# A change to a kernel

A Trainium2 kernel in Tile. Each change is traced through the code before it is run; then its result is given, and at the end why.

## The inputs

From the reference program:

~~~python
kernel_name = 'mk_conv_attn_hybrid_d2_conv_nchw256_99c4c0'
~~~

The reference program's inputs, by name, type and shape:

~~~text
x: float32 [2, 256, 48, 48]
L0_conv_Wq: float32 [256, 256]
L0_conv_bq: float32 [256]
L0_conv_Wk: float32 [256, 256]
L0_conv_bk: float32 [256]
L0_conv_Wv: float32 [256, 256]
L0_conv_bv: float32 [256]
L0_conv_Wp: float32 [64, 2]
L0_conv_bp: float32 [64]
L0_conv_Wfc: float32 [2304, 256]
L0_conv_w1: float32 [256, 1, 3, 3]
L0_conv_w2: float32 [256, 1, 3, 3]
L0_conv_rate1: float32 []
L0_conv_rate2: float32 []
L1_attn_W_in: float32 [1160, 256]
L1_attn_conv_w: float32 [640, 4]
L1_attn_conv_b: float32 [640]
L1_attn_dt_bias: float32 [8]
L1_attn_A_log: float32 [8]
L1_attn_Dp: float32 [8]
L1_attn_gnorm_w: float32 [512]
L1_attn_norm_w: float32 [256]
L1_attn_W_out: float32 [256, 512]
L1_ffn_Wg: float32 [256, 8]
L1_ffn_bg: float32 [8]
L1_ffn_W1: float32 [8, 256, 1024]
L1_ffn_b1: float32 [8, 1024]
L1_ffn_W2: float32 [8, 1024, 256]
L1_ffn_b2: float32 [8, 256]
~~~

## The kernel

This version passes the check below. Parts that the changes do not touch are left out, as marked.

~~~python
from contextlib import ExitStack
import numpy as np
import concourse.bass as bass
import concourse.tile as tile
from concourse import mybir
from concourse._compat import with_exitstack
F32 = mybir.dt.float32
I32 = mybir.dt.int32
AF = mybir.ActivationFunctionType
ALU = mybir.AluOpType
AX = mybir.AxisListType
P = 128
B, C, H, W = 2, 256, 48, 48
N = H * W
NH = C // P
HD = 64
PAD = 3
QR, QC = 8, 16
NRB, NCB = H // QR, W // QC
NKEY = (QR + 2 * PAD) * (QC + 2 * PAD)
NEG = -3.0e38
DI, DS, SH = 512, 64, 8
NK = DI // P
CONV = DI + 2 * DS
NM = CONV // P
TB = QR * W
NJ = TB // P
NBLK = N // TB
E, HID = 8, 1024
NHC = HID // P
# ... lines 31 to 34 left out
RW = C + 4
BIG = 2 * P
KBIG, KSML = NT // BIG, NT // P
EARLY = -((-2 * N + E * (BIG - 1)) // BIG)
NBIG = -((-2 * NT + E * (BIG - 1)) // BIG)
# ... lines 40 to 49 stand in the diff
    for _use in _uses.split():
        BANKS[_use] = _uses.split()[0], _n
def _columns(*parts):
    d, n = {}, 0
    for name, k in parts:
# ... lines 55 to 57 left out
_VEC, NVEC = _columns(
    ("bq", NH), ("bk", NH), ("bv", NH), ("bp", 1), ("wp", 2), ("w1", NH * 9), ("w2", NH * 9), ("norm_w", NH),
    ("gnorm_w", NK), ("conv_w", NM * 4), ("conv_b", NM), ("Dp", NK),
)
_ROW, NROW = _columns(("dt_bias", SH), ("A_log", SH), ("bg", E), ("rate1", 1), ("rate2", 1))
_CST, NCST = _columns(
    ("ident", P), ("le", P), ("lt", P), ("group", P), ("lin", W), ("rank", E), ("tri", E * E), ("base", E),
    ("eid", E), ("kbig", E * KBIG), ("ksml", E * KSML), ("iota", NBIG), ("tok", NJ),
)
def bcast(ap, axis, shape):
# ... lines 68 to 100 stand in the diff
        self.ctx, self.tc, self.nc = ctx, tc, tc.nc
        self.ins, self.out = ins, out
    def pool(self, name, bufs, ctx=None, **kw):
        return (ctx or self.ctx).enter_context(self.tc.tile_pool(name=name, bufs=bufs, **kw))
    def bank(self, use):
        tag, n = BANKS[use]
        return self.ps.tile([P, 512], F32, tag=tag, name=tag, bufs=n)
    def setup(self):
        nc, ins = self.nc, self.ins
        self.ps = self.pool("ps", 1, space=bass.MemoryType.PSUM)
# ... lines 111 to 114 left out
        nc.sync.dma_start(cst, ins["cst"])
        vec = const.tile([P, NVEC], F32, name="vec")
        nc.sync.dma_start(vec, ins["vec"])
        row = const.tile([P, NROW], F32, name="row")
        nc.sync.dma_start(row, ins["row"].to_broadcast([P, NROW]))
        self.c = {k: cst[:, a:b] for k, (a, b) in _CST.items()}
        self.v = {k: vec[:, a:b] for k, (a, b) in _VEC.items()}
        self.r = {k: row[:, a:b] for k, (a, b) in _ROW.items()}
# ... lines 123 to 126 left out
        nc.vector.memset(self.ones, 1.0)
    def rsqrt(self, out, in_, eps, scale=1.0):
        nc = self.nc
        k = in_.shape[-1]
# ... lines 131 to 139 stand in the diff
            k = piece.shape[0]
            self.nc.tensor.transpose(ps[: piece.shape[-1], n : n + k], piece, self.ident[:k, :k])
            n += k
    def layer0_setup(self, ctx):
        nc, ins, v, r = self.nc, self.ins, self.v, self.r
        wts = self.pool("l0w", 1, ctx)
        w = {}
        for k in ("Wq", "Wk", "Wv"):
            w[k] = wts.tile([P, NH, C], F32, name=k)
            nc.sync.dma_start(w[k], ins[k].rearrange("(h p) o -> p h o", p=P))
        new = lambda name, shape: wts.tile(shape, F32, name=name)
        bq8, bkp, rbv = (new(k, [P, NH]) for k in ("bq8", "bkp", "rbv"))
# ... lines 152 to 154 left out
        w2r = new("w2r", [P, NH * 9])
        nc.vector.tensor_scalar(w2r, v["w2"], r["rate2"], None, ALU.mult)
        pec, per = new("pec", [P, W]), new("per", [P, H])
        nc.vector.tensor_scalar(pec, self.c["lin"], v["wp"][:, 0:1], None, ALU.mult)
        nc.vector.tensor_scalar(per, self.c["lin"], v["wp"][:, 1:2], None, ALU.mult)
        if PE_TAPS:
            diag = new("diag", [P, NH, PE_TAPS, P])
            for h in range(NH):
                for i, k in enumerate(TAPS[:PE_TAPS]):
                    nc.gpsimd.tensor_scalar(diag[:, h, i, :], self.ident, v["w1"][:, 9 * h + k : 9 * h + k + 1], None, ALU.mult)
            w["diag"] = diag
        self.l0 = dict(w, bq8=bq8, bkp=bkp, rbv=rbv, w2r=w2r, pec=pec, per=per)
# ... lines 167 to 172 stand in the diff
        for h in range(NH):
            x = xn[:, h, :]
            nc.sync.dma_start(x, self.ins["x"][b, h * P : (h + 1) * P, :])
            st = self.small.tile([P, 6, 6], F32, tag="gst", name="gst", bufs=2)
            for i in range(6):
                nc.vector.bn_stats(st[:, i, :], x[:, i * 384 : (i + 1) * 384])
            mv = self.small.tile([P, 2], F32, tag="gmv", name="gmv")
            nc.vector.bn_aggr(mv, st)
            ps = self.bank("keys")
            nc.tensor.matmul(ps[:, 0:1], lhsT=self.c["group"], rhs=mv[:, 0:1], start=True, stop=True)
            mean = self.small.tile([P, 1], F32, tag="gmean", name="gmean")
            nc.vector.tensor_copy(mean, ps[:, 0:1])
            d = self.small.tile([P, 1], F32, tag="gd", name="gd")
            nc.vector.tensor_sub(d, mv[:, 0:1], mean)
            vd = self.small.tile([P, 1], F32, tag="gvd", name="gvd")
            nc.vector.scalar_tensor_tensor(vd, d, d, mv[:, 1:2], ALU.mult, ALU.add)
            ps = self.bank("keys")
            nc.tensor.matmul(ps[:, 0:1], lhsT=self.c["group"], rhs=vd, start=True, stop=True)
            rstd = self.small.tile([P, 1], F32, tag="grstd", name="grstd")
            self.rsqrt(rstd, ps[:, 0:1], 1e-5)
            nc.vector.tensor_scalar(x, x, mean, rstd, ALU.subtract, ALU.mult)
            yield
        self.xn = xn
# ... lines 196 to 210 stand in the diff
        cols = slice(rb * TB, (rb + 1) * TB)
        val = self.att.tile([P, NJ, C], F32, tag="v", name="v", bufs=1)
        for j in range(NJ):
            ps = self.bank("keys")
            tok = slice(rb * TB + j * P, rb * TB + (j + 1) * P)
            self.project(ps[:, :C], lambda k: xn[:, k, tok], lambda k: l0["Wv"][:, k, :])
            nc.scalar.copy(val[:, j, :], ps[:, :C])
        nc.sync.dma_start(self.values[b][cols, :].rearrange("(j p) c -> p j c", p=P), val)
# ... lines 219 to 236 stand in the diff
        cols = slice(rb * TB, (rb + 1) * TB)
        for h in range(NH):
            ps = self.bank("keys")
            self.project(ps[:, :TB], lambda k: l0["Wq"][:, k, h * P : (h + 1) * P], lambda k: xn[:, k, cols])
            nc.scalar.activation(
                q[:, h].rearrange("p b (r c) -> p r b c", r=QR), ps[:, :TB].rearrange("p (r b c) -> p r b c", r=QR, b=NCB),
# ... lines 243 to 251 stand in the diff
            if PE_TAPS:
# ... lines 253 to 262 stand in the diff
                src, dst = grid(xn[:, h, :], H)[:, ri, ci], own[:, ro, co]
                w = self.v["w1"][:, 9 * h + k : 9 * h + k + 1]
                if i == 0 and PE_TAPS:
# ... lines 266 to 270 left out
                if i % 2 == 0:
                    yield
            nc.scalar.activation(own, own, AF.Relu)
# ... lines 274 to 279 stand in the diff
                x = grid(row["res"][:, h, :], QR)[:, ro, co]
                self.nc.vector.scalar_tensor_tensor(
                    x, row["hid"][:, h, ri.start - rb * QR + 1 : ri.stop - rb * QR + 1, ci], self.l0["w2r"][:, 9 * h + k : 9 * h + k + 1], x,
# ... lines 283 to 307 stand in the diff
                ps = self.bank("att")
                nc.tensor.matmul(
                    ps[:, :nkey], lhsT=row["q"][rows, h, cb, :],
                    rhs=key[rows, h, r0 - rb * QR + PAD : r1 - rb * QR + PAD, c0:c1], start=True, stop=True,
                )
                nc.vector.tensor_tensor_reduce(
                    prob[:, j, :nkey], ps[:, :nkey], mask[:, :nkey], 1.0, NEG, ALU.add, ALU.max, top[:, j : j + 1]
# ... lines 315 to 317 left out
            for j in range(2):
                nc.scalar.activation(
                    prob[:, j, :nkey], prob[:, j, :nkey], AF.Exp, bias=ntop[:, j : j + 1], accum_out=den[:, j : j + 1]
# ... lines 321 to 323 left out
            for j in range(2):
                nc.scalar.activation(prob[:, j, :nkey], prob[:, j, :nkey], AF.Copy, scale=rden[:, j : j + 1])
            yield
            pt = att.tile([P, 2, 3, P], F32, tag="pt", name="pt")
            for j in range(2):
                ps = self.bank("att")
                for i, (k0, nk) in enumerate(chunks):
                    nc.tensor.transpose(ps[:nk, i * P : (i + 1) * P], prob[:, j, k0 : k0 + nk], self.ident)
                nc.scalar.copy(pt[:step, j, : nch - 1, :].rearrange("p i q -> p (i q)"), ps[:step, : (nch - 1) * P])
                nc.scalar.copy(pt[:last, j, nch - 1, :], ps[:last, (nch - 1) * P : nch * P])
            yield
            po = self.bank("av")
            for i, (k0, nk) in enumerate(chunks):
                for j in range(2):
                    a = 2 * h + j
                    nc.tensor.matmul(
                        po[j * HD : (j + 1) * HD, :P], lhsT=val[:nk, i, a * HD : (a + 1) * HD], rhs=pt[:nk, j, i, :],
                        start=i == 0, stop=i == nch - 1,
                    )
            x = grid(row["res"][:, h, :], QR)[:, :, cb * QC : (cb + 1) * QC]
# ... lines 344 to 360 stand in the diff
                if 0 <= rb - 1 < NRB:
                    streams.append(self.layer0_queries(rb - 1, rows[b]))
                if rb == NRB and b + 1 < B:
                    streams[-1] = chain(streams[-1], self.group_norm(b + 1))
                if 0 <= rb < NRB:
# ... lines 366 to 373 stand in the diff
        new = lambda name, shape: wts.tile(shape, F32, name=name)
        win = new("win", [P, NH, DI + CONV])
        nc.sync.dma_start(win, ins["W_in"][:, : DI + CONV].rearrange("(h p) o -> p h o", p=P))
        wdg = new("wdg", [P, NH, SH + E])
        nc.sync.dma_start(wdg[:, :, :SH], ins["W_in"][:, DI + CONV :].rearrange("(h p) o -> p h o", p=P))
        nc.sync.dma_start(wdg[:, :, SH:], ins["Wg"].rearrange("(h p) o -> p h o", p=P))
        wout = new("wout", [P, NK, C + E])
        nc.sync.dma_start(wout[:, :, :C], ins["W_out"].rearrange("(h p) o -> p h o", p=P))
# ... lines 382 to 384 left out
        dph = new("dph", [P, NK])
        nc.vector.tensor_scalar(dph, v["Dp"], 0.5, None, ALU.mult)
        with ExitStack() as tmp:
            wo = self.pool("wo", 1, tmp).tile([P, NH, DI], F32, name="wo")
            nc.sync.dma_start(wo, ins["W_outT"].rearrange("(h p) o -> p h o", p=P))
            ps = self.bank("front")
            for k in range(NK):
                self.project(
                    ps[:, k * E : (k + 1) * E], lambda h: wo[:, h, k * P : (k + 1) * P], lambda h: wdg[:, h, SH:]
                )
            self.project(ps[:, NK * E : (NK + 1) * E], lambda h: self.ones, lambda h: wdg[:, h, SH:])
            nc.vector.tensor_copy(wout[:, :, C:], ps[:, : NK * E].rearrange("p (k e) -> p k e", k=NK))
            sg = new("sg", [P, E])
            nc.vector.tensor_copy(sg, ps[:, NK * E : (NK + 1) * E])
        for k in range(NH):
            for w in (win[:, k, :], wdg[:, k, :SH]):
                nc.gpsimd.tensor_scalar(w, w, v["norm_w"][:, k : k + 1], None, ALU.mult)
        for k in range(NK):
            w = wout[:, k, :]
            nc.gpsimd.tensor_scalar(w, w, v["gnorm_w"][:, k : k + 1], None, ALU.mult)
        states = [new(f"state{i}", [P, NK, P]) for i in range(2)]
        for s in states:
            nc.gpsimd.memset(s, 0.0)
# ... lines 408 to 413 stand in the diff
        tiny = lambda name, n=NJ: small.tile([P, n], F32, tag=name, name=name)
        x = self.res.tile([P, NH, TB], F32, tag="x", name="x", bufs=1)
        nc.sync.dma_start(x, self.x[b][blk])
        t = m.tile([P, NJ, C], F32, tag="t", name="t", bufs=1)
        st = small.tile([P, NJ, 6], F32, tag="lst", name="lst")
        mv = small.tile([P, NJ, 2], F32, tag="lmv", name="lmv")
        for j in range(NJ):
            ps = self.bank("front")
            self.transposes(ps, [x[:, h, j * P : (j + 1) * P] for h in range(NH)])
            nc.scalar.copy(t[:, j, :], ps[:, :C])
# ... lines 424 to 437 left out
        tr = m.tile([P, NJ, C], F32, tag="tr", name="tr", bufs=3)
# ... lines 439 to 445 left out
        xnt = m.tile([P, NH, 3 + TB], F32, tag="xnt", name="xnt", bufs=3)
        if blk == 0:
            nc.gpsimd.memset(xnt[:, :, 0:3], 0.0)
        else:
            nc.gpsimd.tensor_copy(xnt[:, :, 0:3], self.xnt[b][:, :, TB:])
        self.xnt[b] = xnt
        for k in range(NH):
            ps = self.bank("front")
            self.transposes(ps, [t[:, j, k * P : (k + 1) * P] for j in range(NJ)])
            nc.scalar.copy(xnt[:, k, 3:], ps[:, :TB])
        yield
        pd = self.bank("front")
        for j in range(NJ):
            cols = slice(3 + j * P, 3 + (j + 1) * P)
            self.project(pd[:, j * 16 : (j + 1) * 16], lambda k: xnt[:, k, cols], lambda k: wdg[:, k, :])
# ... lines 461 to 464 left out
        ga = small.tile([P, NJ, E], F32, tag="ga", name="ga", bufs=3)
# ... lines 466 to 470 left out
        ps = self.bank("front")
# ... lines 472 to 474 left out
        nc.scalar.copy(flat(sums), ps[:, : NJ * SH])
        nc.vector.tensor_scalar(flat(a), ps[:, : NJ * SH], -1.0, None, ALU.mult)
        ps = self.bank("front")
        nc.tensor.transpose(ps[: NJ * SH, :P], flat(a), self.ident)
        cum = small.tile([NJ * SH, P], F32, tag="cum", name="cum")
        nc.vector.tensor_copy(cum, ps[: NJ * SH, :P])
        g = b * NBLK + blk
# ... lines 482 to 487 stand in the diff
        wc = self.v["conv_w"]
        cc = m.tile([P, TB], F32, tag="cc", name="cc")
        for i in (NM - 1, *range(NM - 1)):
            ps = self.bank("xbc")
            self.project(ps[:, : 3 + TB], lambda k: win[:, k, DI + i * P : DI + (i + 1) * P], lambda k: xnt[:, k, :])
            nc.scalar.activation(
                xc[:, i, :], ps[:, 3 : 3 + TB], AF.Identity, bias=self.v["conv_b"][:, i : i + 1],
                scale=wc[:, 4 * i + 3 : 4 * i + 4],
            )
            for k in range(3):
# ... lines 498 to 504 stand in the diff
            if i == NM - 1:
                for k in range(2):
                    nc.sync.dma_start(cc[k * DS : (k + 1) * DS, :], xc[DS:P, NM - 1, :])
        rows = m.tile([P, NJ, RW], F32, tag="rows", name="rows")
        gl = small.tile([P, NJ, E], F32, tag="gl", name="gl", bufs=3)
        block.update(
            xc=xc, cc=cc, gl=gl, rows=rows, mv2=small.tile([P, NJ, 2], F32, tag="mv2", name="mv2"),
            rs2=small.tile([P, NJ], F32, tag="rs2", name="rs2"),
        )
        yield
    def softplus(self, x):
# ... lines 516 to 522 left out
        nc.vector.tensor_sub(c, e, c)
        nc.vector.reciprocal(e, w)
        nc.vector.tensor_mul(c, c, e)
# ... lines 526 to 531 stand in the diff
        n = blk * NJ + j
        cols = slice(j * P, (j + 1) * P)
        hp = lambda ap: ap.rearrange("p (s q) -> p s q", s=SH)
        kq = lambda ap: ap.rearrange("p (k q) -> p k q", k=NK)
        row = m.tile([P, SH, P], F32, tag="row", name="row")
        nc.sync.dma_start(
# ... lines 538 to 544 stand in the diff
        end = small.tile([P, NK], F32, tag="end", name="end")
        nc.gpsimd.tensor_copy(end, ec[:, :, P - 1])
        mt = row
        for s in range(SH):
            nc.scalar.activation(mt[:, s, :], row[:, s, :], AF.Relu, bias=sums[:, j, s : s + 1])
        nc.scalar.activation(mt, mt, AF.Exp, scale=-1.0)
# ... lines 551 to 564 stand in the diff
        nc.vector.tensor_tensor(mt, mt, bcast(gm, 1, [P, SH, P]), ALU.mult)
        if n > 0:
            m2 = ec
            nc.gpsimd.tensor_tensor(m2, bcast(cc[:, cols], 1, [P, NK, P]), ec, ALU.mult)
        yield
        ps = self.bank("scan")
        for k in range(NK):
            self.project(
# ... lines 573 to 575 left out
        z = m.tile([P, DI], F32, tag="z", name="z")
        nc.scalar.activation(z, ps, AF.Tanh, scale=0.5)
# ... lines 578 to 580 left out
        pst = self.bank("scan")
        for k in range(2):
            nc.tensor.matmul(
                pst[k * DS : (k + 1) * DS, :C], lhsT=btt, rhs=hp(xw)[:, k::2, :], start=True, stop=True
            )
        new = self.state[b] = m.tile([P, NK, DS], F32, tag="state", name="state")
# ... lines 587 to 589 left out
        else:
            nc.vector.tensor_tensor(new, old, bcast(end, 2, [P, NK, DS]), ALU.mult)
            nc.vector.tensor_add(new, pst, new)
        for k in range(2):
            rows = slice(k * DS, (k + 1) * DS)
            nc.scalar.activation(l1["states"][n % 2][rows, :, rows], new[rows], AF.Copy, scale=0.5)
        py = self.bank("py")
        for s in range(SH):
            nc.tensor.matmul(
                py[s % 2 * HD : (s % 2 + 1) * HD, s // 2 * P : (s // 2 + 1) * P],
                lhsT=xd[:, s * HD : (s + 1) * HD], rhs=mt[:, s, :], start=s < 2, stop=n == 0 and s >= SH - 2,
            )
        yield
        if n > 0:
            for k in range(NK):
                nc.tensor.matmul(
                    py[:, k * P : (k + 1) * P], lhsT=l1["states"][(n - 1) % 2][:, k, :], rhs=m2[:, k, :],
                    start=False, stop=k == NK - 1,
                )
        y = m.tile([P, DI], F32, tag="y", name="y")
        for k in range(NK):
            nc.vector.scalar_tensor_tensor(
                kq(y)[:, k], xc[:, k, cols], l1["dph"][:, k : k + 1], kq(py)[:, k], ALU.mult, ALU.add
# ... lines 613 to 616 left out
    def mamba_tail(self, j, block):
        nc, l1, small, m = self.nc, self.l1, self.small, self.m
        y, g = block["y", j], block["g"]
        sq = m.tile([P, DI], F32, tag="z", name="sq")
        nc.scalar.activation(sq, y, AF.Square)
        nc.gpsimd.tensor_add(sq[:, :C], sq[:, :C], sq[:, C:])
        nc.gpsimd.tensor_add(sq[:, :P], sq[:, :P], sq[:, P:C])
        yield
        ps = self.bank("tail")
        for k in range(NK):
            nc.tensor.matmul(
                ps[:, : C + E], lhsT=y[:, k * P : (k + 1) * P], rhs=l1["wout"][:, k, :], start=k == 0, stop=k == NK - 1
            )
        nc.tensor.matmul(ps[:, C + E : C + E + 1], lhsT=sq[:, :P], rhs=self.ones[:, 0:1], start=True, stop=True)
        rg = small.tile([P, 1], F32, tag="rg", name="rg")
        self.rsqrt(rg, ps[:, C + E : C + E + 1], 1e-5, 1.0 / DI)
        h = block["tr"][:, j, :]
        nc.vector.scalar_tensor_tensor(h, ps[:, :C], rg, h, ALU.mult, ALU.add)
        nc.vector.scalar_tensor_tensor(
            block["gl"][:, j, :], ps[:, C : C + E], rg, block["ga"][:, j, :], ALU.mult, ALU.add
        )
        yield
        t0 = g * TB + j * P
        put = nc.sync.dma_start(self.out[t0 : t0 + P, :], h)
        self.alone(put, "sums", "no tile adds to these tokens yet")
        self.firsts.append(put.ins)
        st = small.tile([P, 6], F32, tag="lst2", name="lst2")
        mv, rs = block["mv2"][:, j, :], block["rs2"][:, j : j + 1]
        nc.vector.bn_stats(st, h)
        nc.vector.bn_aggr(mv, st)
        self.rsqrt(rs, mv[:, 1:2], 1e-5)
        nc.vector.tensor_scalar(block["rows"][:, j, :C], h, mv[:, 0:1], rs, ALU.subtract, ALU.mult)
        if j == NJ - 1:
            yield
            shape = [P, NJ, E]
            dm = small.tile([P, NJ], F32, tag="dm", name="dm")
            nc.vector.tensor_sub(dm, block["mean"][:, :, 0], block["mv2"][:, :, 0])
            lg = small.tile(shape, F32, tag="lg", name="lg")
            nc.vector.tensor_tensor(lg, bcast(dm, 2, shape), bcast(l1["sg"], 1, shape), ALU.mult)
            nc.vector.tensor_add(lg, lg, block["gl"])
            nc.vector.tensor_tensor(lg, lg, bcast(block["rs2"], 2, shape), ALU.mult)
            nc.vector.tensor_tensor(lg, lg, bcast(self.r["bg"], 1, shape), ALU.add)
# ... lines 659 to 684 stand in the diff
        rank = bcast(self.c["rank"], 1, shape)
        def first_max(name, x):
            top = small.tile([P, NJ], F32, tag=f"top{name}", name="top")
# ... lines 688 to 696 left out
        rest = small.tile(shape, F32, tag="rest", name="rest")
        nc.vector.scalar_tensor_tensor(rest, oh1, NEG, lg, ALU.mult, ALU.add)
        top2, oh2, _ = first_max("2", rest)
        both = small.tile(shape, F32, tag="both", name="both")
        nc.vector.tensor_add(both, oh1, oh2)
        ps = self.bank("tail")
# ... lines 703 to 705 left out
        before = small.tile([P, NJ + 1, E], F32, tag="before", name="before")
        nc.vector.tensor_copy(before[:, 0, :], self.base)
        for j in range(NJ):
            nc.vector.tensor_add(before[:, j + 1, :], before[:, j, :], ps[:, (NJ + j) * E : (NJ + j + 1) * E])
        self.base = before[:, NJ, :]
        place = small.tile(shape, F32, tag="place", name="place")
        nc.vector.tensor_tensor(
            place, before[:, :NJ, :], ps[:, 0 : NJ * E].rearrange("p (j e) -> p j e", j=NJ), ALU.add
        )
        slot = small.tile([P, 2, NJ], F32, tag="slot", name="slot")
        for i, oh in enumerate((oh1, oh2)):
            nc.vector.tensor_tensor(oh, oh, place, ALU.mult)
            nc.vector.tensor_reduce(slot[:, i, :], oh, AX.X, ALU.add)
        index = small.tile([P, 2, NJ], I32, tag="index", name="index")
        nc.vector.tensor_copy(index, slot)
# ... lines 721 to 726 left out
        nc.vector.tensor_copy(rows[:, :, C], s)
        nc.vector.tensor_mul(rows[:, :, C + 1], e, s)
        nc.vector.tensor_copy(rows[:, :, C + 2], pick1)
        nc.vector.tensor_scalar(rows[:, :, C + 3], self.c["tok"], float(g * TB), None, ALU.add)
        for j in range(NJ):
            for i in range(2):
                put = nc.gpsimd.indirect_dma_start(
                    self.xs, bass.IndirectOffsetOnAxis(ap=index[:, i, j : j + 1], axis=0), rows[:, j, :], None
                )
                self.alone(put, "rows", "no two rows go to one place, and none to one that is being read")
                self.puts.append(put.ins)
    def experts_setup(self):
        nc = self.nc
        self.xs = self.dram.tile([PADR + P, RW], F32, name="xs")
        put = nc.sync.dma_start(self.xs[PADR : PADR + P, :], self.ins["pad"])
        self.alone(put, "rows", "apart from all other rows")
        self.pads = [put.ins]
        put = nc.sync.dma_start(self.out[NT : NT + P, :], self.ins["pad"][:, :C])
        self.alone(put, "sums", "apart from all tokens")
        self.base = self.c["base"]
        self.puts, self.firsts, self.last = [], [put.ins], None
        self.used = self.const.tile([P, E], F32, name="used")
        nc.vector.memset(self.used, 0.0)
    def alone(self, put, group, reason):
        self.tc.declare_no_dep(put.ins, group=group, reason=reason)
        self.tc.add_to_no_dep_group(group, put.ins)
    def after(self, put, group, members, reason):
        for i in members:
            self.tc.add_manual_dep(
                put.ins, i.name, mybir.DependencyInfo(mybir.DependencyClass.Sync, mybir.DependencyReason.DATA),
                reason=reason,
            )
        self.tc.declare_no_dep(put.ins, group=group, keep=members, reason=reason)
        self.tc.add_to_no_dep_group(group, put.ins)
    def tables(self, ctx, big, sml):
# ... lines 762 to 772 left out
        def before(name, n):
# ... lines 774 to 778 left out
        def tiles(name, n, rows, start, m, spare):
# ... lines 780 to 794 left out
            first = new(name + "first", [P, m])
# ... lines 796 to 799 left out
            step = new(name + "step", [P, m])
# ... lines 801 to 819 left out
        if sml:
            rest, start = new("rest", [P, E]), new("start2", [P, E])
# ... lines 822 to 839 left out
    def experts(self, items):
        nc, ins = self.nc, self.ins
        sp, wp, hp = nc.sync, self.ew, self.eh
        def load(table, i, nb):
# ... lines 844 to 852 left out
            self.after(get, "rows", waits, "the rows, put there without an order")
            with self.tc.issue_after(get.ins):
                v = sp.value_load(reg[0:1, 1, i : i + 1], min_val=0, max_val=(E - 1) * P)
                self.last = sp.dma_start(w, ins["We"][bass.ds(v, P), :]).ins
            return w, xg, rank[:, i : i + 1], nb
        def run(w, xg, rank, nb):
            n = nb * P
            w1 = w[:, : NH * HID].rearrange("p (k o) -> p k o", k=NH)
            w2 = w[:, NH * HID : NH * HID + NHC * C].rearrange("p (k o) -> p k o", k=NHC)
            b1 = w[:, NH * HID + NHC * C : NH * HID + NHC * C + NHC]
            b2 = w[:, EW - C :]
            xt = hp.tile([P, NH, BIG], F32, tag="xt", name="xt")
            ps = self.bank("att")
            for k in range(NH):
# ... lines 867 to 870 left out
            nc.vector.tensor_copy(xt[:, :, :n], ps[:, : NH * n].rearrange("p (k q) -> p k q", k=NH))
# ... lines 872 to 879 left out
            hid = hp.tile([P, NHC, BIG], F32, tag="hid", name="hid")
            for c in range(NHC):
                ps = self.bank("att")
                for k in range(NH):
                    nc.tensor.matmul(
                        ps[:, :n], lhsT=w1[:, k, c * P : (c + 1) * P], rhs=xt[:, k, :n],
                        start=k == 0, stop=k == NH - 1,
                    )
                nc.scalar.activation(hid[:, c, :n], ps[:, :n], AF.Gelu, bias=b1[:, c : c + 1])
# ... lines 889 to 891 left out
            for i in range(nb):
                po = self.bank("po")[:, :C]
                for c in range(NHC):
                    nc.tensor.matmul(
                        po, lhsT=hid[:, c, i * P : (i + 1) * P], rhs=w2[:, c, :], start=c == 0, stop=c == NHC - 1
                    )
                y = hp.tile([P, C], F32, tag="y", name="y", bufs=4)
# ... lines 899 to 903 left out
                self.after(put, "sums", waits, "the tokens themselves, and the sums of the tile before")
                self.firsts.append(put.ins)
                yield
        before = iter(())
        for i, item in enumerate(items):
            t = run(*load(*item))
            for _ in range(4):
                next(t)
                yield
            yield from before
            yield i
            before = t
        yield from before
    def run(self):
        self.setup()
        self.mamba_setup()
        self.experts_setup()
        self.x = [self.dram.tile([NBLK, P, NH, TB], F32, name=f"x{b}") for b in range(B)]
        self.res = self.pool("res", 4)
        with ExitStack() as l1:
            self.m = self.pool("m", 2, l1)
            mambas = [self.mamba_steps(b) for b in range(B)]
# ... lines 926 to 951 stand in the diff
            big, sml = self.tables(ffn, NBIG - EARLY, NSML)
            self.fill(ffn)
            n, order = NBIG - EARLY, []
# ... lines 955 to 961 stand in the diff
def _masks():
    def often(i, n, size, block):
        lo, hi = max(0, i * block - PAD), min(size, (i + 1) * block + PAD)
        m = np.zeros((block, hi - lo), np.float64)
        for q in range(block):
            for d in range(-PAD, PAD + 1):
# ... lines 968 to 971 left out
    out = np.zeros((9, P, NKEY), np.float32)
    for a, rb in enumerate((0, 1, NRB - 1)):
        for b, cb in enumerate((0, 1, NCB - 1)):
            r, c = often(rb, NRB, H, QR), often(cb, NCB, W, QC)
# ... lines 976 to 979 left out
def _constants():
# ... lines 981 to 983 left out
    parts = {
# ... lines 985 to 991 left out
    cst = np.concatenate([np.asarray(parts[k], np.float32) for k in _CST], axis=1)
    pad = np.zeros((P, RW), np.float32)
    pad[:, C + 3] = NT + i
    return {"cst": cst, "amask": _masks(), "pad": pad}
def _arrays(i):
    i = {k: np.asarray(a) for k, a in i.items()}
    l0 = lambda k: i["L0_conv_" + k]
    at = lambda k: i["L1_attn_" + k]
    ff = lambda k: i["L1_ffn_" + k]
    cols = lambda a: a.reshape(-1, P).T
    taps = lambda a, k: a.reshape(-1, P, k).transpose(1, 0, 2).reshape(P, -1)
    vec = {
        "bq": cols(l0("bq")), "bk": cols(l0("bk")), "bv": cols(l0("bv")), "bp": cols(np.tile(l0("bp"), 2)),
        "wp": np.tile(l0("Wp"), (2, 1)), "w1": taps(l0("w1"), 9), "w2": taps(l0("w2"), 9),
        "norm_w": cols(at("norm_w")), "gnorm_w": cols(at("gnorm_w")), "conv_w": taps(at("conv_w"), 4),
        "conv_b": cols(at("conv_b")), "Dp": cols(np.repeat(at("Dp"), HD)),
    }
    row = {
        "dt_bias": at("dt_bias"), "A_log": at("A_log"), "bg": ff("bg"),
        "rate1": l0("rate1").reshape(1), "rate2": l0("rate2").reshape(1),
    }
    byp = lambda a, k: a.reshape(E, k, P, -1).transpose(0, 2, 1, 3).reshape(E, P, -1)
    experts = np.concatenate(
        [byp(ff("W1"), NH), byp(ff("W2"), NHC), byp(ff("b1"), NHC), np.tile(ff("b2")[:, None, :], (1, P, 1))], axis=2
    )
    out = {
        "x": i["x"].reshape(B, C, N),
        "Wq": l0("Wq").T, "Wk": l0("Wk").T, "Wv": l0("Wv").T,
        "W_in": at("W_in").T, "W_out": at("W_out").T, "W_outT": at("W_out"),
        "Wg": ff("Wg"), "We": experts.reshape(E * P, EW),
        "vec": np.concatenate([vec[k] for k in _VEC], axis=1),
        "row": np.concatenate([row[k] for k in _ROW])[None, :],
# ... lines 1024 to 1026 left out
def kernel(**inputs):
# ... lines 1028 to 1031 left out
    ins = {
# ... lines 1033 to 1041 left out
~~~

## The check

Each version is built for the chip and then run in the instruction-level simulator with its race detector on. The run must end, and the outputs must be finite and agree with the reference within bounds. A version can fail by a data race, a semaphore race, a deadlock, NaN or inf, wrong values, a read of memory that it has not written, or a refusal by the build. The simulator fills memory that was never written with NaN and refuses most reads of bytes that still belong to an earlier tile. Tile gives a tile its slot at its first write; tiles of one tag take their slots in the order in which the code first writes them, while other ready work may be reordered; a deadlock over slots is found when the kernel is built. The race detector takes semaphore waits and drains, with what follows from them, as order. Queue order serves between TensorE's matmuls and transposes, except in the row-tile case below; on another engine it does not order a compute instruction's write after an earlier compute instruction's read, whatever the distance. It also counts as data races, when nothing orders them, two engines on one PSUM bank and 32-partition quadrant, reads included; two matmuls from different row tiles of one tiling mode into one bank and quadrant; and two Pool instructions in which different Q7 cores both read or both write the same 16 partitions, the cores being counted from each operand's start partition. A wait on an engine's compute instruction covers its earlier compute instructions. Most reads of SBUF or PSUM bytes last written under another tensor's name are refused, padding included.

## Change 1, to the kernel above

~~~diff
--- before.py
+++ after.py
@@ -40,10 +40,12 @@
 NSML = (2 * NT + E * (P - 1)) // P - 2 * NBIG
 EW = NH * HID + NHC * C + NHC + C
 TAPS = (4, 0, 3, 6, 2, 5, 8, 1, 7)
+NSTT = 6
 PE_TAPS = 3
 RESERVE = 3
 LEAD = 3
-AHEAD = 300, 0, 0, 0, 0
+SLOTS = NBLK + 2
+EARLY1 = 2
 LAST = NRB + 1
 BANKS = {}
 for _n, _uses in ((2,"keys att"),(1,"po av conv"),(1,"front"),(1,"xbc"),(1,"scan"),(1,"py"),(1,"tail")):
@@ -68,33 +70,38 @@
     return ap.unsqueeze(axis).to_broadcast(shape)
 def grid(ap, r):
     return ap.rearrange("p (r c) -> p r c", r=r)
-def together(*streams):
-    streams = list(streams)
-    while streams:
-        for s in list(streams):
-            if next(s, StopIteration) is StopIteration:
-                streams.remove(s)
-        yield
-def chain(*streams):
-    for s in streams:
-        yield from s
-def part(stream):
-    for s in stream:
-        yield
-        if s is not None:
-            return
-def ahead(tc, stream, by):
-    while True:
-        tc.cur_priority -= by
-        try:
-            mark = next(stream)
-        except StopIteration:
-            return
-        finally:
-            tc.cur_priority += by
-        yield mark
-def drain(stream):
-    for _ in stream:
+class Steps:
+    def __init__(self, stream, n):
+        self.stream, self.n = iter(stream), n
+    def __iter__(self):
+        return self.stream
+def chain(*parts):
+    def steps():
+        for part in parts:
+            yield from part
+    return Steps(steps(), sum(part.n for part in parts))
+def merge(*parts):
+    def steps():
+        left = [[0, i, part] for i, part in enumerate(parts)]
+        while left:
+            p = min(left, key=lambda p: ((p[0] + 0.5) / max(p[2].n, 1), p[1]))
+            if next(p[2].stream, StopIteration) is StopIteration:
+                left.remove(p)
+            else:
+                p[0] += 1
+                yield
+    return Steps(steps(), sum(part.n for part in parts))
+def counted(n):
+    return lambda f: lambda *args: Steps(f(*args), n)
+def take(part, n):
+    def steps():
+        for _ in range(n):
+            if next(part.stream, StopIteration) is StopIteration:
+                return
+            yield
+    return Steps(steps(), n)
+def drain(part):
+    for _ in part:
         pass
 class Kernel:
     def __init__(self, ctx, tc, ins, out):
@@ -131,9 +138,17 @@
         t = self.small.tile([P, k], F32, tag=f"rs{k}", name="rs")
         nc.vector.tensor_scalar(t, in_, scale, eps, ALU.mult, ALU.add)
         nc.gpsimd.tensor_tensor(out, t, self.half[:, :k], ALU.pow)
-    def project(self, ps, lhs, rhs):
+    def project(self, ps, lhs, rhs, first=None):
         for k in range(NH):
-            self.nc.tensor.matmul(ps, lhsT=lhs(k), rhs=rhs(k), start=k == 0, stop=k == NH - 1)
+            i = self.nc.tensor.matmul(ps, lhsT=lhs(k), rhs=rhs(k), start=k == 0, stop=k == NH - 1)
+            if k == 0:
+                self.follow(i, first)
+    def follow(self, inst, first):
+        if first is not None:
+            self.tc.add_manual_dep(
+                inst.ins, first.ins.name, mybir.DependencyInfo(mybir.DependencyClass.Sync, mybir.DependencyReason.DATA),
+                reason="the tile that the results go to",
+            )
     def transposes(self, ps, pieces):
         n = 0
         for piece in pieces:
@@ -167,6 +182,7 @@
         self.values = [self.dram.tile([N, C], F32, name=f"values{b}") for b in range(B)]
         self.img = self.pool("img", 1, ctx)
         self.att = self.pool("att", 2, ctx)
+    @counted(NH)
     def group_norm(self, b):
         nc = self.nc
         xn = self.img.tile([P, NH, N], F32, tag="xn", name="xn")
@@ -196,15 +212,17 @@
     def ring(self, rows, name, rb, pad):
         tile_ = rows[rb][name] = self.img.tile([P, NH, QR + 2 * pad, W], F32, tag=name, name=name, bufs=3)
         above = rows[rb - 1][name] if rb > 0 else None
+        first = None
         if above is not None:
-            self.nc.scalar.copy(tile_[:, :, 0:pad, :], above[:, :, QR : QR + pad, :])
-        return tile_, above
+            first = self.nc.scalar.copy(tile_[:, :, 0:pad, :], above[:, :, QR : QR + pad, :])
+        return tile_, above, first
     def taps(self, rb, order=TAPS):
         for k in order:
             di, dj = k // 3 - 1, k % 3 - 1
             r0, r1 = max(rb * QR, -di), min((rb + 1) * QR, H - di)
             c0, c1 = max(0, -dj), min(W, W - dj)
             yield k, slice(r0 + di, r1 + di), slice(c0 + dj, c1 + dj), slice(r0 - rb * QR, r1 - rb * QR), slice(c0, c1)
+    @counted(2)
     def layer0_keys(self, b, rb, rows):
         nc, l0 = self.nc, self.l0
         xn = self.xn
@@ -219,18 +237,19 @@
         yield
         pe = self.att.tile([P, QR, W], F32, tag="pe", name="pe", bufs=1)
         shape = [P, QR, W]
-        key, above = self.ring(rows, "key", rb, PAD)
+        key, above, first = self.ring(rows, "key", rb, PAD)
         nc.gpsimd.tensor_tensor(
             pe, bcast(l0["pec"], 1, shape), bcast(l0["per"][:, rb * QR : (rb + 1) * QR], 2, shape), ALU.add
         )
         for h in range(NH):
             ps = self.bank("keys")
-            self.project(ps[:, :TB], lambda k: l0["Wk"][:, k, h * P : (h + 1) * P], lambda k: xn[:, k, cols])
+            self.project(ps[:, :TB], lambda k: l0["Wk"][:, k, h * P : (h + 1) * P], lambda k: xn[:, k, cols], first)
             own = key[:, h, PAD : PAD + QR, :]
             nc.vector.scalar_tensor_tensor(own, grid(ps[:, :TB], QR), l0["bkp"][:, h : h + 1], pe, ALU.add, ALU.add)
         if above is not None:
             nc.scalar.copy(above[:, :, PAD + QR :, :], key[:, :, PAD : 2 * PAD, :])
         yield
+    @counted(NH)
     def layer0_queries(self, rb, rows):
         nc, l0, xn = self.nc, self.l0, self.xn
         q = rows[rb]["q"] = self.att.tile([P, NH, NCB, P], F32, tag="q", name="q")
@@ -243,9 +262,10 @@
                 AF.Identity, bias=l0["bq8"][:, h : h + 1], scale=HD ** -0.5,
             )
             yield
+    @counted(2 * (NSTT // 2) + 1)
     def layer0_conv1(self, rb, rows):
         nc, xn = self.nc, self.xn
-        hid, above = self.ring(rows, "hid", rb, 1)
+        hid, above, first = self.ring(rows, "hid", rb, 1)
         for h in range(NH):
             own = hid[:, h, 1 : 1 + QR, :]
             base = None
@@ -253,10 +273,12 @@
                 ps = self.bank("conv")
                 base = grid(ps[:, :TB], QR)
                 for i, (k, ri, ci, ro, co) in enumerate(self.taps(rb, TAPS[:PE_TAPS])):
-                    nc.tensor.matmul(
+                    mm = nc.tensor.matmul(
                         base[:, ro, co], lhsT=self.l0["diag"][:, h, i, :], rhs=grid(xn[:, h, :], H)[:, ri, ci],
                         start=i == 0, stop=i == PE_TAPS - 1,
                     )
+                    if i == 0:
+                        self.follow(mm, first)
             side = (1, 7) if rb else (7, 1)
             rest = [k for k in TAPS[PE_TAPS:] if k not in side]
             for i, (k, ri, ci, ro, co) in enumerate(self.taps(rb, (*side, *rest) if PE_TAPS else TAPS)):
@@ -274,6 +296,7 @@
         if above is not None:
             nc.scalar.copy(above[:, :, 1 + QR :, :], hid[:, :, 1:2, :])
         yield
+    @counted(9)
     def layer0_conv2(self, b, rb, row):
         for k, ri, ci, ro, co in self.taps(rb):
             for h in range(NH):
@@ -283,25 +306,28 @@
                     ALU.mult, ALU.add,
                 )
             yield
-        self.nc.sync.dma_start(self.x[b][rb], row["res"])
-    def attend(self, b, rb, cb, row):
+    @counted(4)
+    def attend(self, b, rb, cb, row, h):
         nc, l0, att, key = self.nc, self.l0, self.att, row["key"]
         r0, r1 = max(0, rb * QR - PAD), min(H, (rb + 1) * QR + PAD)
         c0, c1 = max(0, cb * QC - PAD), min(W, (cb + 1) * QC + PAD)
         nc_, nkey = c1 - c0, (r1 - r0) * (c1 - c0)
         step = P // nc_ * nc_
         chunks = [(i, min(step, nkey - i)) for i in range(0, nkey, step)]
-        mask = att.tile([P, NKEY], F32, tag="mask", name="mask")
-        kind = lambda i, n: 0 if i == 0 else 2 if i == n - 1 else 1
-        nc.sync.dma_start(mask[:, :nkey], self.ins["amask"][kind(rb, NRB) * 3 + kind(cb, NCB), :, :nkey])
-        val = att.tile([P, 3, C], F32, tag="val", name="val")
-        values = self.values[b].rearrange("(r c) o -> r c o", r=H)
-        for i, (k0, nk) in enumerate(chunks):
-            a = r0 + k0 // nc_
-            nc.sync.dma_start(val[:nk, i, :], values[a : a + nk // nc_, c0:c1, :])
+        if h == 0:
+            mask = att.tile([P, NKEY], F32, tag="mask", name="mask")
+            kind = lambda i, n: 0 if i == 0 else 2 if i == n - 1 else 1
+            nc.sync.dma_start(mask[:, :nkey], self.ins["amask"][kind(rb, NRB) * 3 + kind(cb, NCB), :, :nkey])
+            val = att.tile([P, 3, C], F32, tag="val", name="val")
+            values = self.values[b].rearrange("(r c) o -> r c o", r=H)
+            for i, (k0, nk) in enumerate(chunks):
+                a = r0 + k0 // nc_
+                nc.sync.dma_start(val[:nk, i, :], values[a : a + nk // nc_, c0:c1, :])
+            row["mask", cb], row["val", cb] = mask, val
+        mask, val = row["mask", cb], row["val", cb]
         nch, last = len(chunks), chunks[-1][1]
-        for h in range(NH):
-            prob = att.tile([P, 2, NKEY], F32, tag="prob", name="prob", bufs=3)
+        if 1:
+            prob = att.tile([P, 2, NKEY], F32, tag="prob", name="prob", bufs=2)
             top, ntop, den, rden = (self.small.tile([P, 2], F32, tag=k, name=k) for k in ("top", "ntop", "den", "rden"))
             for j in range(2):
                 rows = slice(j * HD, (j + 1) * HD)
@@ -344,17 +370,27 @@
             nc.vector.scalar_tensor_tensor(x, grid(po[:, :P], QR), l0["rbv"][:, h : h + 1], x, ALU.add, ALU.add)
             yield
     def layer0_values(self, b, rb, row):
-        res = row["res"] = self.res.tile([P, NH, TB], F32, tag="res", name="res", bufs=3)
-        cols = slice(rb * TB, (rb + 1) * TB)
-        self.nc.sync.dma_start(res, self.ins["x"][b, :, cols].rearrange("(h p) n -> p h n", p=P))
-        yield from together(
-            self.attend(b, rb, 1, row), chain(self.attend(b, rb, 0, row), self.attend(b, rb, 2, row))
+        def start():
+            res = row["res"] = self.res.tile([P, NH, TB], F32, tag="res", name="res", bufs=3)
+            cols = slice(rb * TB, (rb + 1) * TB)
+            self.nc.sync.dma_start(res, self.ins["x"][b, :, cols].rearrange("(h p) n -> p h n", p=P))
+            yield
+        def end():
+            self.nc.sync.dma_start(self.x[b][rb], row["res"])
+            yield
+        att = lambda cb, h: self.attend(b, rb, cb, row, h)
+        before, self.rest = self.rest, chain(att(2, 1), Steps(end(), 1))
+        return chain(
+            Steps(start(), 1), merge(
+                self.layer0_conv2(b, rb, row),
+                chain(merge(before, att(0, 0)), merge(att(0, 1), att(1, 0)), merge(att(1, 1), att(2, 0))),
+            )
         )
-        yield from self.layer0_conv2(b, rb, row)
     def layer0_steps(self):
         rows = [[{} for _ in range(NRB)] for _ in range(B)]
-        yield from self.group_norm(0)
-        for step in range(LAST + NRB + 2):
+        out = []
+        self.rest = Steps((), 0)
+        for step in range(LAST + NRB + 3):
             streams = []
             for b in range(B):
                 rb = step - b * LAST
@@ -366,8 +402,12 @@
                     streams.append(chain(self.layer0_keys(b, rb, rows[b]), self.layer0_conv1(rb, rows[b])))
                 if 0 <= rb - 2 < NRB:
                     streams.append(self.layer0_values(b, rb - 2, rows[b][rb - 2]))
-            yield from together(*streams)
-            yield step
+                if rb - 2 == NRB:
+                    streams.append(self.rest)
+                    self.rest = Steps((), 0)
+            out.append(merge(*streams))
+        out[0] = chain(self.group_norm(0), out[0])
+        return out
     def mamba_setup(self):
         nc, ins, r, v = self.nc, self.ins, self.r, self.v
         wts = self.pool("l1w", 1)
@@ -408,6 +448,7 @@
         self.l1 = dict(win=win, wdg=wdg, wout=wout, na=na, dph=dph, sg=sg, states=states)
         self.cum = self.dram.tile([B * NBLK, NJ * SH, P], F32, name="cum")
         self.state, self.xnt = {}, {}
+    @counted(4)
     def mamba_norm(self, b, blk, block):
         nc, l1, small, m = self.nc, self.l1, self.small, self.m
         wdg = l1["wdg"]
@@ -482,6 +523,7 @@
         nc.sync.dma_start(self.cum[g], cum)
         block.update(g=g, xnt=xnt, dt=dt, sums=sums, ga=ga, tr=tr, mean=mv)
         yield
+    @counted(NM + 1)
     def mamba_conv(self, block):
         nc, small, m, win, xnt = self.nc, self.small, self.m, self.l1["win"], block["xnt"]
         xc = m.tile([P, NM, TB], F32, tag="xc", name="xc")
@@ -498,7 +540,7 @@
                 nc.vector.scalar_tensor_tensor(
                     xc[:, i, :], ps[:, k : k + TB], wc[:, 4 * i + k : 4 * i + k + 1], xc[:, i, :], ALU.mult, ALU.add
                 )
-            th = m.tile([P, TB], F32, tag="th", name="th", bufs=1)
+            th = m.tile([P, TB], F32, tag="th", name="th", bufs=2)
             nc.scalar.activation(th, xc[:, i, :], AF.Tanh, scale=0.5)
             nc.vector.scalar_tensor_tensor(xc[:, i, :], th, 1.0, xc[:, i, :], ALU.add, ALU.mult)
             yield
@@ -526,6 +568,7 @@
         nc.scalar.activation(w, w, AF.Ln)
         nc.vector.tensor_add(w, w, c)
         nc.vector.scalar_tensor_tensor(x, x, 0.0, w, ALU.max, ALU.add)
+    @counted(5)
     def scan_chunk(self, b, blk, j, block):
         nc, small, l1, m = self.nc, self.small, self.l1, self.m
         xnt, xc, cc, sums = (block[k] for k in ("xnt", "xc", "cc", "sums"))
@@ -538,7 +581,7 @@
             row.rearrange("p s t -> p (s t)"),
             self.cum[block["g"], j * SH : (j + 1) * SH, :].rearrange("s t -> (s t)").unsqueeze(0).to_broadcast([P, SH * P]),
         )
-        ec = m.tile([P, NK, P], F32, tag="ec", name="ec")
+        ec = m.tile([P, NK, P], F32, tag="ec", name="ec", bufs=1)
         for k in range(2):
             rows = slice(k * DS, (k + 1) * DS)
             nc.scalar.activation(ec[rows], row[rows, k::2, :], AF.Exp, scale=-1.0)
@@ -551,14 +594,14 @@
         pg = self.bank("scan")
         nc.tensor.matmul(pg[:, 0:P], lhsT=xc[0:DS, NM - 1, cols], rhs=cc[0:DS, cols], start=True, stop=True)
         nc.tensor.transpose(pg[:, P : P + DS], xc[0:DS, NM - 1, cols], self.ident[:DS, :DS])
-        gm = m.tile([P, P], F32, tag="gm", name="gm")
+        gm = m.tile([P, P], F32, tag="gm", name="gm", bufs=1)
         nc.vector.scalar_tensor_tensor(gm, pg[:, 0:P], 0.25, self.c["le"], ALU.mult, ALU.mult)
-        btt = m.tile([P, DS], F32, tag="btt", name="btt")
+        btt = m.tile([P, DS], F32, tag="btt", name="btt", bufs=1)
         nc.scalar.activation(btt, pg[:, P : P + DS], AF.Copy, scale=0.5)
         yield
         ps = self.bank("scan")
         self.transposes(ps, [xc[:, k, cols] for k in range(NK)])
-        xd = m.tile([P, DI], F32, tag="xd", name="xd")
+        xd = m.tile([P, DI], F32, tag="xd", name="xd", bufs=1)
         nc.vector.tensor_tensor(hp(xd), hp(ps), bcast(block["dt"][:, j, :], 2, [P, SH, HD]), ALU.mult)
         xw = m.tile([P, DI], F32, tag="xw", name="xw", bufs=1)
         nc.gpsimd.tensor_tensor(hp(xw), hp(xd), mt[:, :, P - 1 : P].to_broadcast([P, SH, HD]), ALU.mult)
@@ -659,26 +702,22 @@
             self.gate(g, lg, block["rows"])
         yield
     def mamba_steps(self, b):
-        blocks, tail = [{} for _ in range(NBLK)], iter(())
+        blocks, tail, out = [{"g": b * NBLK + blk} for blk in range(NBLK)], Steps((), 0), []
         for step in range(NBLK + 2):
-            def scan(blk, tail):
-                for j in range(NJ):
-                    yield from together(ahead(self.tc, self.scan_chunk(b, blk, j, blocks[blk]), AHEAD[0]), ahead(self.tc, tail, AHEAD[1]))
-                    tail = self.mamba_tail(j, blocks[blk])
-                self.tail = tail
             streams = []
             if step >= 2:
-                streams.append(scan(step - 2, tail))
+                scans = []
+                for j in range(NJ):
+                    scans.append(merge(self.scan_chunk(b, step - 2, j, blocks[step - 2]), tail))
+                    tail = Steps(self.mamba_tail(j, blocks[step - 2]), 3 + (j == NJ - 1))
+                streams.append(chain(*scans))
             if 1 <= step <= NBLK:
-                streams.append(ahead(self.tc, self.mamba_conv(blocks[step - 1]), AHEAD[2]))
+                streams.append(self.mamba_conv(blocks[step - 1]))
             if step < NBLK:
-                streams.append(ahead(self.tc, self.mamba_norm(b, step, blocks[step]), AHEAD[3]))
-            yield from together(*streams)
-            if step >= 2:
-                tail = self.tail
-            if step == NBLK + 1:
-                yield from tail
-            yield step
+                streams.append(self.mamba_norm(b, step, blocks[step]))
+            out.append(merge(*streams))
+        out.append(tail)
+        return out
     def gate(self, g, lg, rows):
         nc, small = self.nc, self.small
         shape = [P, NJ, E]
@@ -926,26 +965,20 @@
             with ExitStack() as l0:
                 self.layer0_setup(l0)
                 steps = self.layer0_steps()
-                lead, slots = LEAD, NBLK + 2
-                for _ in range(lead):
-                    drain(part(steps))
-                total, done = LAST + NRB + 2 - lead, 0
-                for slot in range(slots):
-                    n = -((slot + 1) * -total // slots) - done
-                    done += n
-                    streams = [part(mambas[0])]
-                    if n:
-                        streams.append(chain(*[part(steps) for _ in range(n)]))
-                    if slot >= slots - 2:
-                        streams.append(part(mambas[1]))
-                    drain(together(*streams))
+                drain(chain(*steps[:LEAD]))
+                rest = steps[LEAD:]
+                cut = lambda i: len(rest) * i // SLOTS
+                for i in range(SLOTS):
+                    streams = [mambas[0][i], chain(*rest[cut(i) : cut(i + 1)])]
+                    if i >= SLOTS - EARLY1:
+                        streams.append(mambas[1][i - SLOTS + EARLY1])
+                    drain(merge(*streams))
             with ExitStack() as ffn:
+                drain(mambas[0][-1])
                 self.experts_pools(ffn, 2)
                 table, = self.tables(ffn, EARLY, 0)
-                tiles = ahead(self.tc, self.experts([(table, i, 2) for i in range(EARLY)]), AHEAD[4])
-                for blk in range(NBLK):
-                    n = (blk + 1) * (EARLY - RESERVE) // NBLK - blk * (EARLY - RESERVE) // NBLK
-                    drain(together(part(mambas[1]), chain(*[part(tiles) for _ in range(n)])))
+                tiles = Steps(self.experts([(table, i, 2) for i in range(EARLY)]), EARLY * 7)
+                drain(merge(take(tiles, 7 * (EARLY - RESERVE)), chain(*mambas[1][EARLY1:])))
                 drain(tiles)
         with ExitStack() as ffn:
             self.experts_pools(ffn, 3)
@@ -955,7 +988,7 @@
             for i in range(n):
                 order.append((big, i, 2))
                 order += [(sml, k, 1) for k in range(i * NSML // n, (i + 1) * NSML // n)]
-            drain(self.experts(order))
+            drain(Steps(self.experts(order), 1))
 @with_exitstack
 def tile_kernel(ctx, tc, ins, out):
     Kernel(ctx, tc, ins, out).run()
~~~

### Trace

1. Hunks in order.
- Constants: NSTT=6, SLOTS=8, EARLY1=2; AHEAD is removed.
- `together/part/ahead` become `Steps`, `chain`, `merge`, `counted`, `take`. These fix the order in which code is emitted.
- `project` and `follow` gain a manual dependency from the first matmul to a ring copy; PSUM tags "keys" and "po" (for the use "conv") are touched.
- `ring` returns a third value, `first`.
- keys, queries, conv1, conv2 and group_norm get counts. conv2 loses the store of `row["res"]` to `self.x[b][rb]`.
- `attend` is split per `h`; mask and val are kept in the row dict, and prob goes from bufs 3 to 2.
- `layer0_values` gets `start`, `end` and `self.rest`; the store to `self.x` moves into `end`.
- `layer0_steps` and `mamba_steps` return lists.
- th goes to bufs 2; ec, gm, btt and xd go to bufs 1.
- `run` merges the lists by SLOTS, and the FFN part uses `take`.

2. The merge rule. Each part has key `(p[0] + 0.5) / max(p[2].n, 1)`, and the lowest key runs one segment. A part that outruns its count still ends by StopIteration, so nothing is lost. `Steps((), 0)` ends at once. Generators start lazily, while `layer0_values` and `attend(...)` are called at construction. Their arguments are row dicts filled later, so no missing key comes from eager building alone. `row["res"]` is set in `start()`, which is chained ahead of conv2.

3. Ring tile `key`, tag "key", bufs=3. At step s, `layer0_keys(s)` takes the slot of key(s-3), while the deferred `att(2, 1)` of row s-3 also runs in step s. Can the slot be asked for before its last reader is emitted? Step s has queries (n=2), keys+conv1 (n=2+7=9) and values.
- The before part counts 4+1=5, so the inner chain is 9+8+8=25. With conv2 (9) that is 34, and with start 35.
- The ring sits in the second segment of keys, at key 1.5/9=0.167. Values segments with (k+0.5)/35 < 0.167 are k=0..5.
- These are start, chain0, conv2, chain1, chain2, chain3.
- The inner chain begins with merge(before, att00): before at 0.1, then att at 0.125, then before at 0.3.
- chain0 is therefore the first segment of att(2,1), which holds both `rhs=key[rows, h, ...]` matmuls.
The last key(s-3) reads precede the ring, which closes this for a middle step.

4. `follow`. The named instruction is the scalar copy in `ring`, emitted before the matmul, and that copy depends on nothing the matmul produces. The edge points backward in emission, so this line makes no cycle. For rb=0, `first` is None and nothing is added.

5. mask and val, two slots. Row r writes cb0, cb1 and cb2 in att(0,0), att(1,0) and att(2,0). The cb1 write needs the slot of the previous row's cb2, whose last reader is in `before`, which finished in the preceding merge. The cb2 write needs the slot of cb0, last used in att(0,1), one merge earlier. Closed. prob with two slots serves at most two attends at a time, and each one's last prob read is its transposes, before its end. Closed.

6. The store to `self.x`. The removed line `self.nc.sync.dma_start(self.x[b][rb], row["res"])` ended the row's own step. It now stands in `end()`, and `before, self.rest = self.rest, chain(att(2, 1), Steps(end(), 1))` puts it into the next row's values. Row 0 has its values built at step 2 (rb-2=0), so `end` of row 0 is emitted in step 3, inside values(1). Who reads x[0][0], and when?

7. The reader is `mamba_norm(0, 0)`: `nc.sync.dma_start(x, self.x[b][blk])`, in its first segment, with no yield before it in the printed lines. It is `mambas[0][0]`. In `run`, `drain(chain(*steps[:LEAD]))` emits steps 0, 1 and 2 only. With 13 steps left, cut is 0,1,3,4,6,8,9,11,13, so slot 0 merges `mambas[0][0]` (n=4) with steps[3] (n=2+9+35=46).
- The first norm segment has key 0.5/4=0.125. Step 3 segments with (k+0.5)/46 < 0.125 are k=0..5, so six segments of step 3 precede the load.

8. Where does `end` of row 0 fall? In merge(before 5, att00 4) the keys run .1, .125, .3, .375, .5, .625, .7, .875, .9. `end` is the ninth, index 8. In the merge with conv2 its key is 8.5/25=0.34, with conv2 segments .056, .167 and .278 ahead. With start it is values index 12, and 12.5/35=0.357. Within step 3, about sixteen segments stand before it. Six is fewer than sixteen, so the load from x[0][0] is emitted before the only store to it. No earlier write touches the DRAM tile "x0": `self.x = [self.dram.tile(...)]` writes nothing.

9. Could dependency tracking still order them rightly? Dependencies follow the access history in code order. A load traced before the store is a read without a producer, and the later store becomes write-after-read. The load therefore gets bytes never written, of a tile that has no first write at that point. `self.x` is not an input, so no other data stands there.

10. Slot 1 as a second trip: norm(0,1) comes in merge(conv 7, norm 4), n=11. Norm starts second, at 1.5/11=0.136, against steps 4 and 5, n=92. About twelve segments of step 4 come first, while `end` of row 1 is near index 16. Here too the load precedes the store. Slot 3 takes x[0][3], which is stored in step 6 in slot 2, so later blocks are in order. The fault lies at the start.

11. Remaining places. The tail of `mambas[0]` is drained before the FFN pools. The last tail of `mambas[1]` is the last element of `mambas[1][EARLY1:]`. In `mamba_steps`, "g" is set at construction and updated to the same value in norm. ec, gm, btt and xd with one slot are reused chunk after chunk. The `m2 = ec` reader of one chunk is emitted before the next chunk, since scans are chained. `take` closes over the same stream that `drain(tiles)` finishes. No earlier fault shows in these.

12. Weighing. The read of x[0][0] before its store follows from printed counts and holds on every schedule, since emission order sets the dependencies. NaN reaching the output would only be its consequence, and a slot deadlock is merely possible. The forecast is a refusal over a read of memory never written, at the first norm load of block 0.

Verdict before the run: it reads memory that it has not written, or goes out of bounds (chance of passing: 6 in 100).

### Result

The version produced NaN or inf.

~~~text
NonfiniteError: x0_129 has 98304 nan elements, 100%
~~~

## Trying a fix

Steps 7 to 10 found this fault. `x0_129` is the DRAM tile "x0"; 98304 = 128 * 2 * 384 is one block, all NaN. Blocks 0 and 1 both need their stores emitted earlier; `LEAD = 4` covers both and keeps the deferred `end`.

~~~diff
--- before.py
+++ after.py
@@ -44,5 +44,5 @@
 PE_TAPS = 3
 RESERVE = 3
-LEAD = 3
+LEAD = 4
 SLOTS = NBLK + 2
 EARLY1 = 2
~~~

Row r of batch 0 is stored in step r + 3. Twelve steps remain, cut at 0, 1, 3, 4, 6, 7, 9, 10, 12, so each norm load now follows its store; batch 1 needs steps 10 and 11 before slots 6 and 7, and has them. Tile sizes and slot counts stay. The remaining risk is a second fault behind the NaN, or a slot order in lines left out, since the streams now meet at other points. Chance of passing: 85 in 100.

The patched version passed the check.

The run confirms that `LEAD = 4` cures the fault, and no second fault showed; the patched version was not run on a chip. Blocks 0 and 1 of batch 0 both have their stores emitted first. It gives up the overlap of step 3 with slot 0, while the deferred `end` and the merged streams remain. The printed counts show no other load of `self.x` ahead of its store. No hunk was tested alone.

## Why change 1 failed

Dependencies follow the order in which the code emits accesses, so a load emitted before the only store of its block gets no producer. Before the change, `layer0_conv2` stored row 0 at the end of step 2, which `LEAD = 3` drained ahead of slot 0. A chip would be harmed too: the load comes before the store and takes whatever bytes HBM holds (not run).

The trace in hindsight. The cause was right, but the form was not: step 12 forecast "a refusal over a read of memory never written", while the run reported NaN in x0 itself, the tile that is loaded; step 12 had expected NaN only as a consequence that reaches the output. Steps 6 to 8 decided it, and their counts of 6, 16, 46 and 0.357 hold. Step 10 is false in "conv 7" and "n=11": CONV is 640, so NM is 5, the count is 6 and n is 10. The norm key is then 0.15, not "0.136", and fourteen segments precede, not "about twelve"; the load of x[0][1] still comes before its store, after sixteen. In the patched version step 4, with that store, is emitted in slot 0. Step 12's possible slot deadlock did not show: the failing version was built and ran, and the patched version passed.

To carry over. When a store is deferred into a later step of a software pipeline, recount for each block, the first ones above all, whether the code still emits its store before the load that reads it, since the code's order decides which one comes first.
